# Target attention: value and output projections applied as two per-round matmuls instead of a folded per-head weight, with the epilogue moved to later slots and the u_pad copy issued earlier

A Trainium2 kernel in raw Bass, reviewed for correctness before it was run.

## The reference

~~~python
import numpy as np
import jax
import jax.numpy as jnp
def _softmax(x, axis=-1):
    return jax.nn.softmax(x, axis=axis)
def _gelu(x):
    return jax.nn.gelu(x, approximate=True)
def _silu(x):
    return jax.nn.silu(x)
def _sigmoid(x):
    return jax.nn.sigmoid(x)
def _layernorm(x, axis=-1, eps=1e-05):
    m = jnp.mean(x, axis=axis, keepdims=True)
    v = jnp.var(x, axis=axis, keepdims=True)
    return (x - m) / jnp.sqrt(v + eps)
def _scatter_add(tgt, idx, src, axis=0):
    return tgt.at[idx].add(src)
def _segment_sum(src, seg, n):
    return jax.ops.segment_sum(src, seg, n)
kernel_name = 'mk_rec_standalone_d1_rec_r8_dde62c'
def setup_inputs(seed: int=0):
    np.random.seed(seed)
    _w = jnp.asarray
    def _rec_inputs():
        import jax
        import jax.numpy as jnp
        _rk = jax.random.key(seed)
        r_target_item = -9.80646e-05 + 1.00041 * jax.random.normal(jax.random.fold_in(_rk, 1), (2048, 128), jnp.float32)
        r_history_sequence = -9.97791e-05 + 0.999858 * jax.random.normal(jax.random.fold_in(_rk, 2), (2048, 200, 128), jnp.float32)
        r_mask = jax.random.randint(jax.random.fold_in(_rk, 3), (2048, 200), 0, 2, jnp.int32)
        return (r_target_item, r_history_sequence, r_mask)
    r_target_item, r_history_sequence, r_mask = _rec_inputs()
    def _L0_rec_setup():
        import jax, jax.numpy as jnp
        import numpy as np
        B, S, D = (512, 200, 128)
        A, H = (128, 4)
        HD = A // H
        SCALE = HD ** 0.5
        NEG = -1000000000.0
        key = jax.random.key(seed)
        ks = jax.random.split(key, 7)
        return {'target_item': jax.random.normal(ks[0], (B, D), dtype=jnp.float32), 'history_sequence': jax.random.normal(ks[1], (B, S, D), dtype=jnp.float32), 'mask': jax.random.randint(ks[2], (B, S), 0, 2, dtype=jnp.int32), 'W_q': jax.random.normal(ks[3], (D, A), dtype=jnp.float32) / np.sqrt(D), 'W_k': jax.random.normal(ks[4], (D, A), dtype=jnp.float32) / np.sqrt(D), 'W_v': jax.random.normal(ks[5], (D, A), dtype=jnp.float32) / np.sqrt(D), 'W_o': jax.random.normal(ks[6], (A, D), dtype=jnp.float32) / np.sqrt(A)}
    _L0_rec_all = _L0_rec_setup()
    _L0_rec_in = {k: v for k, v in _L0_rec_all.items() if k in ('W_q', 'W_k', 'W_v', 'W_o')}
    del _L0_rec_all
    return {'r_target_item': r_target_item, 'r_history_sequence': r_history_sequence, 'r_mask': r_mask, 'L0_rec_W_q': _L0_rec_in['W_q'], 'L0_rec_W_k': _L0_rec_in['W_k'], 'L0_rec_W_v': _L0_rec_in['W_v'], 'L0_rec_W_o': _L0_rec_in['W_o']}
def reference(r_target_item, r_history_sequence, r_mask, L0_rec_W_q, L0_rec_W_k, L0_rec_W_v, L0_rec_W_o):
    import jax
    import jax.numpy as jnp
    def _L0_rec_ref(target_item, history_sequence, mask, W_q, W_k, W_v, W_o):
        import jax, jax.numpy as jnp
        import numpy as np
        B, S, D = (512, 200, 128)
        A, H = (128, 4)
        HD = A // H
        SCALE = HD ** 0.5
        NEG = -1000000000.0
        b = target_item.shape[0]
        q = (target_item @ W_q).reshape(b, H, HD)
        k = (history_sequence @ W_k).reshape(b, S, H, HD)
        v = (history_sequence @ W_v).reshape(b, S, H, HD)
        scores = jnp.einsum('bhd,bshd->bhs', q, k) / SCALE
        scores = jnp.where(mask[:, None, :] == 0, NEG, scores)
        attn = jax.nn.softmax(scores, axis=-1)
        out = jnp.einsum('bhs,bshd->bhd', attn, v).reshape(b, A)
        return out @ W_o
    y = _L0_rec_ref(r_target_item, r_history_sequence, r_mask, L0_rec_W_q, L0_rec_W_k, L0_rec_W_v, L0_rec_W_o)
    return y
_drawn_inputs = setup_inputs
def setup_inputs(seed=0):
    import zlib
    import numpy as np
    out = dict(_drawn_inputs(seed))
    spreads = {}
    factors = {}
    for name, (base, spread) in spreads.items():
        noise = np.random.default_rng([zlib.crc32(name.encode()), seed]).standard_normal(out[name].shape)
        drawn = base * np.exp(spread * noise) if base else spread * noise
        out[name] = jnp.asarray(drawn.astype(out[name].dtype))
    for name, factor in factors.items():
        out[name] = (out[name] * factor).astype(out[name].dtype)
    return out
~~~

## The kernel before

This version passed the check below.

~~~python
from contextlib import ExitStack
import concourse.bass as bass
from concourse import mybir
ALU = mybir.AluOpType
ACT = mybir.ActivationFunctionType
F32 = mybir.dt.float32
I32 = mybir.dt.int32
def target_attention(nc, target, history, mask, w_q, w_k, w_v, w_o, out):
    B, S, D = history.shape
    P = 128
    H = 4
    HD = D // H
    HALF = S // 2
    SPLIT = 96
    TILES = 4
    PAIR = 2
    QUAD = 4
    STEP = TILES * PAIR
    STEPS = 4
    GROUPS = 4
    GROUP = STEP * STEPS
    SLOTS = STEPS * GROUPS
    ROUND = GROUP * GROUPS
    ROUNDS = B // ROUND
    BANKS = STEP // 2
    LAG_S = 1
    LAG_C = 6
    TAIL = 7
    NEG = 1e9
    INV_SCALE = float(HD) ** -0.5
    assert D == P and H * GROUP == P and HALF <= P and B % ROUND == 0
    history_v = history.rearrange("b (p t) d -> p b (t d)", t=2)
    with ExitStack() as ctx:
        def sb(name, shape, dt=F32):
            return ctx.enter_context(nc.sbuf_tensor(name, shape, dt))
        def ps(name, shape):
            return ctx.enter_context(nc.psum_tensor(name, shape, F32))
        def sem(name):
            return ctx.enter_context(nc.semaphore(name))
        hist = sb("hist", [P, SLOTS, STEP, 2, D])
        hist_t = [sb(f"hist_t{i}", [P, STEP, S]) for i in range(2)]
        u_pad = [sb(f"u_pad{i}", [P, STEPS, TILES, 32]) for i in range(2)]
        p_pad = [sb(f"p_pad{i}", [P, 2, STEPS // 2, TILES, 32]) for i in range(2)]
        x_sb = sb("x_sb", [P, D])
        x_t = sb("x_t", [P, ROUND])
        u_sb = sb("u_sb", [P, ROUND, H])
        pair_sel = sb("pair_sel", [P, PAIR])
        quad_sel = sb("quad_sel", [P, QUAD])
        sel_sum = sb("sel_sum", [P, PAIR])
        mask_sb = [sb(f"mask{g}", [P, S], I32) for g in range(GROUPS)]
        keep = [sb(f"keep{i}", [P, S]) for i in range(2)]
        fill = [sb(f"fill{i}", [P, S]) for i in range(2)]
        half_score = sb("half_score", [P, S])
        full_score = sb("full_score", [P, S])
        kept = sb("kept", [P, S])
        neg_score = sb("neg_score", [P, S])
        neg_max = sb("neg_max", [P, 1])
        probs = sb("probs", [P, S])
        row_sum = sb("row_sum", [P, 1])
        inv_sum = sb("inv_sum", [P, 1])
        quad_inv = sb("quad_inv", [P, QUAD])
        ctx_part = [sb(f"ctx_part{i}", [P, D]) for i in range(QUAD - 1)]
        ctx_sb = sb("ctx_sb", [P, D])
        ctx_t = sb("ctx_t", [P, H, ROUND])
        out_sb = sb("out_sb", [ROUND, D])
        w_in = sb("w_in", [P, 4, P])
        w_t = sb("w_t", [P, 3, P])
        w_head = sb("w_head", [P, H, 2, P])
        ident = sb("ident", [P, P])
        ps_t = [ps(f"ps_t{q}", [P, 512]) for q in range(BANKS)]
        ps_s = ps("ps_s", [P, 512])
        ps_c = ps("ps_c", [P, 512])
        ps_p = ps("ps_p", [P, 512])
        ps_y = ps("ps_y", [P, 512])
        w_loaded = sem("w_loaded")
        x_loaded = sem("x_loaded")
        hist_loaded = [sem(f"hist_loaded{s}") for s in range(SLOTS)]
        mask_loaded = [sem(f"mask_loaded{g}") for g in range(GROUPS)]
        out_stored = sem("out_stored")
        zeroed = sem("zeroed")
        ident_ready = sem("ident_ready")
        u_pad_zero = sem("u_pad_zero")
        p_pad_zero = sem("p_pad_zero")
        w_t_done = sem("w_t_done")
        w_t_copied = sem("w_t_copied")
        w_head_done = sem("w_head_done")
        w_head_act = sem("w_head_act")
        w_head_dve = sem("w_head_dve")
        x_t_done = sem("x_t_done")
        x_t_copied = sem("x_t_copied")
        u_done = sem("u_done")
        u_copied = sem("u_copied")
        banks_done = sem("banks_done")
        even_copied = sem("even_copied")
        odd_copied = sem("odd_copied")
        u_pad_ready = sem("u_pad_ready")
        fill_ready = sem("fill_ready")
        mask_ready = sem("mask_ready")
        scores_done = sem("scores_done")
        sel_ready = sem("sel_ready")
        half_ready = sem("half_ready")
        scores_read = sem("scores_read")
        kept_ready = sem("kept_ready")
        masked = sem("masked")
        max_ready = sem("max_ready")
        exp_done = sem("exp_done")
        inv_ready = sem("inv_ready")
        probs_t_done = sem("probs_t_done")
        p_pad_ready = sem("p_pad_ready")
        ctx_done = sem("ctx_done")
        quad_inv_ready = sem("quad_inv_ready")
        ctx_part_ready = sem("ctx_part_ready")
        ctx_copied = sem("ctx_copied")
        ctx_t_done = sem("ctx_t_done")
        ctx_t_copied = sem("ctx_t_copied")
        out_done = sem("out_done")
        out_copied = sem("out_copied")
        block = ctx.enter_context(nc.Block())
        def wait(eng, semaphore, rnd, per_round, offset):
            count = rnd * per_round + offset
            if isinstance(rnd, int):
                if count > 0:
                    eng.wait_ge(semaphore, count)
            else:
                assert per_round + offset > 0
                eng.wait_ge(semaphore, count)
        def rounds(eng, one_round):
            one_round(0, range(SLOTS), True, False)
            with eng.Fori(1, ROUNDS) as rnd:
                one_round(rnd, range(SLOTS), False, False)
            one_round(ROUNDS, range(TAIL), False, True)
        def pad_columns(pad, shares, width):
            return bass.AP(pad.tensor, pad.offset,
                           [list(pad.ap[0]), [32 * TILES + width, shares], [32, TILES], [1, width]])
        @block.sync
        def _(sp):
            for n, w in enumerate((w_q, w_k, w_v, w_o)):
                sp.dma_start(w_in[:, n, :], w).then_inc(w_loaded, 16)
            def one_round(rnd, slots, first, tail):
                if tail:
                    return
                wait(sp, x_t_done, rnd, 1, 0)
                sp.dma_start(x_sb[:, :], target[bass.ds(rnd * ROUND, ROUND), :]).then_inc(x_loaded, 16)
                for s in slots:
                    gr, k = divmod(s, STEPS)
                    wait(sp, ctx_done, rnd, SLOTS // 2, s // 2 + 1 - SLOTS // 2)
                    for a, b in ((0, SPLIT), (SPLIT, HALF)):
                        sp.dma_start(
                            hist[a:b, s].rearrange("p b t d -> p b (t d)"),
                            history_v[a:b, bass.ds(rnd * ROUND + s * STEP, STEP), :],
                        ).then_inc(hist_loaded[s], 16)
                    if k == 0:
                        wait(sp, mask_ready, rnd, GROUPS, gr + 1 - GROUPS)
                        rows = mask[bass.ds(rnd * ROUND + gr * GROUP, GROUP), :]
                        sp.dma_start(mask_sb[gr][:, :],
                                     rows.unsqueeze(1).broadcast_to([GROUP, H, S])).then_inc(mask_loaded[gr], 16)
            rounds(sp, one_round)
            sp.wait_ge(out_stored, 16 * ROUNDS)
        @block.gpsimd
        def _(pool):
            pool.memset(ident[:, :], 0.0).then_inc(zeroed, 1)
            pool.wait_ge(zeroed, 1)
            pool.affine_select(out=ident[:, :], in_=ident[:, :], compare_op=ALU.not_equal, fill=1.0,
                               base=0, pattern=[[-1, P]], channel_multiplier=1).then_inc(ident_ready, 1)
            for pad in u_pad:
                pool.memset(pad[:, :, :, :], 0.0).then_inc(u_pad_zero, 1)
            def one_round(rnd, slots, first, tail):
                for s in slots:
                    if (s == 2 * STEPS + 1 or (tail and s == TAIL - 1)) and not first:
                        wait(pool, out_copied, rnd, 1, 0)
                        pool.dma_start(out[bass.ds((rnd - 1) * ROUND, ROUND), :],
                                       out_sb[:, :]).then_inc(out_stored, 16)
            rounds(pool, one_round)
        @block.tensor
        def _(pe):
            pe.wait_ge(ident_ready, 1)
            pe.wait_ge(w_loaded, 64)
            for n in range(3):
                mm = pe.transpose(ps_p[:, n * P:(n + 1) * P], w_in[:, n, :], ident[:, :])
            mm.then_inc(w_t_done, 1)
            pe.wait_ge(w_t_copied, 1)
            for h in range(H):
                rows = slice(h * HD, (h + 1) * HD)
                pe.matmul(ps_t[h][:, 0:P], w_t[rows, 0, :], w_t[rows, 1, :], start=True, stop=True)
                pe.matmul(ps_t[h][:, P:2 * P], w_t[rows, 2, :], w_in[rows, 3, :],
                          start=True, stop=True).then_inc(w_head_done, 1)
            def one_round(rnd, slots, first, tail):
                for s in slots:
                    gr, k = divmod(s, STEPS)
                    if s == 0 and not tail:
                        wait(pe, x_loaded, rnd, 16, 16)
                        wait(pe, ctx_t_copied, rnd, PAIR * GROUPS, -2 * PAIR)
                        pe.transpose(ps_y[:, 0:ROUND], x_sb[:, :], ident[:, :]).then_inc(x_t_done, 1)
                    if not tail:
                        wait(pe, hist_loaded[s], rnd, 32, 32)
                        for q in range(BANKS):
                            if first and s == 0:
                                pe.wait_ge(w_head_act if q % 2 == 0 else w_head_dve, 2)
                            wait(pe, even_copied if q % 2 == 0 else odd_copied, rnd, 2 * SLOTS,
                                 2 * (s - 1) + q // 2 + 1)
                            for j in (2 * q, 2 * q + 1):
                                for t in range(2):
                                    at = (j % 2) * S + t * HALF
                                    mm = pe.transpose(ps_t[q][:, at:at + HALF], hist[0:HALF, s, j, t, :],
                                                      ident[0:HALF, 0:HALF])
                            mm.then_inc(banks_done, 1)
                    if s == 0 and not tail:
                        wait(pe, x_t_copied, rnd, 1, 1)
                        wait(pe, p_pad_ready, rnd, 2 * GROUPS, -2)
                        for h in range(H):
                            mm = pe.matmul(ps_p[:, h * ROUND:(h + 1) * ROUND], w_head[:, h, 0, :],
                                           x_t[:, :], start=True, stop=True)
                        mm.then_inc(u_done, 1)
                    if not (first and s < LAG_S) and not (tail and s >= LAG_S):
                        m = (s - LAG_S) % SLOTS
                        mg, mk = divmod(m, STEPS)
                        wait(pe, even_copied, rnd, 2 * SLOTS, 2 * (s - LAG_S + 1))
                        wait(pe, odd_copied, rnd, 2 * SLOTS, 2 * (s - LAG_S + 1))
                        if mk == 0:
                            wait(pe, u_pad_ready, rnd, GROUPS, mg + 1)
                            wait(pe, scores_read, rnd, GROUPS, mg)
                        for g in range(TILES):
                            mm = pe.matmul(ps_s[32 * g:32 * g + 32, 0:PAIR * S], u_pad[mg % 2][:, mk, g, :],
                                           hist_t[m % 2][:, PAIR * g:PAIR * (g + 1), :],
                                           start=(mk == 0), stop=(mk == STEPS - 1))
                        mm.then_inc(scores_done, 1)
                    if k == 1 and not (first and gr == 0) and not (tail and gr > 0):
                        wait(pe, exp_done, rnd, GROUPS, gr)
                        if gr == 0 and not tail:
                            wait(pe, u_copied, rnd, 1, 1)
                        else:
                            wait(pe, p_pad_ready, rnd, 2 * GROUPS, 2 * (gr - 1))
                        for t in range(2):
                            mm = pe.transpose(ps_p[0:HALF, t * P:(t + 1) * P],
                                              probs[:, t * HALF:(t + 1) * HALF], ident[:, :])
                        mm.then_inc(probs_t_done, 1)
                    if k == 1 and not (first and gr < 2):
                        wait(pe, ctx_copied, rnd, GROUPS, gr - 1)
                        if gr == 0 and not tail:
                            wait(pe, x_t_copied, rnd, 1, 1)
                        elif gr == 2:
                            wait(pe, out_copied, rnd, 1, 0)
                        else:
                            wait(pe, ctx_t_copied, rnd, PAIR * GROUPS, PAIR * (gr - 2))
                        pe.transpose(ps_y[:, P:2 * P], ctx_sb[:, :], ident[:, :]).then_inc(ctx_t_done, 1)
                    if s == STEPS + 2 and not first:
                        wait(pe, ctx_t_copied, rnd, PAIR * GROUPS, 0)
                        for h in range(H):
                            mm = pe.matmul(ps_y[:, 2 * P:3 * P], ctx_t[:, h, :], w_head[:, h, 1, :],
                                           start=(h == 0), stop=(h == H - 1))
                        mm.then_inc(out_done, 1)
                    if s % 2 == 0 and not (first and s < LAG_C) and not (tail and s >= LAG_C):
                        m = (s - LAG_C) % SLOTS
                        mg, mk = divmod(m, STEPS)
                        behind = GROUPS if s < LAG_C else 0
                        if mk == 0:
                            wait(pe, p_pad_ready, rnd, 2 * GROUPS, 2 * (mg + 1 - behind))
                            wait(pe, ctx_copied, rnd, GROUPS, mg - behind)
                        for t in range(2):
                            for g in range(TILES):
                                mm = pe.matmul(ps_c[32 * g:32 * g + 32, :],
                                               p_pad[mg % 2][0:HALF, t, mk // 2, g, :],
                                               hist[0:HALF, m:m + 2, PAIR * g:PAIR * (g + 1), t, :],
                                               start=(mk == 0 and t == 0),
                                               stop=(mk == STEPS - 2 and t == 1))
                        mm.then_inc(ctx_done, 1)
            rounds(pe, one_round)
        @block.scalar
        def _(act):
            act.wait_ge(w_t_done, 1)
            act.copy(w_t[:, :, :], ps_p[:, 0:3 * P].rearrange("p (n c) -> p n c", n=3)).then_inc(w_t_copied, 1)
            for h in (0, 2):
                act.wait_ge(w_head_done, h + 1)
                act.copy(w_head[:, h, :, :],
                         ps_t[h][:, 0:2 * P].rearrange("p (n c) -> p n c", n=2)).then_inc(w_head_act, 1)
            def one_round(rnd, slots, first, tail):
                for s in slots:
                    gr, k = divmod(s, STEPS)
                    if s == 0 and not tail:
                        wait(act, x_t_done, rnd, 1, 1)
                        wait(act, u_done, rnd, 1, 0)
                        act.copy(x_t[:, :], ps_y[:, 0:ROUND]).then_inc(x_t_copied, 1)
                    if not tail:
                        for q in (0, 2):
                            wait(act, banks_done, rnd, BANKS * SLOTS, BANKS * s + q + 1)
                            wait(act, scores_done, rnd, SLOTS, s - 1)
                            act.copy(hist_t[s % 2][:, 2 * q:2 * q + 2, :],
                                     ps_t[q][:, 0:2 * S].rearrange("p (j c) -> p j c", j=2)
                                     ).then_inc(even_copied, 1)
                    if s == 0 and not tail:
                        wait(act, u_done, rnd, 1, 1)
                        wait(act, u_pad_ready, rnd, GROUPS, 0)
                        act.copy(u_sb[:, :, :],
                                 ps_p[:, :].rearrange("p (h b) -> p b h", h=H)).then_inc(u_copied, 1)
                    if k == 0 and not (first and gr == 0) and not (tail and gr > 0):
                        wait(act, max_ready, rnd, GROUPS, gr)
                        wait(act, probs_t_done, rnd, GROUPS, gr - 1)
                        wait(act, inv_ready, rnd, GROUPS, gr - 1)
                        act.activation(probs[:, :], neg_score[:, :], ACT.Exp, bias=neg_max[:, 0:1],
                                       scale=-1.0, accum_out=row_sum[:, 0:1]).then_inc(exp_done, 1)
                    if k == 1 and not (first and gr < 2):
                        g_of = (gr - 2) % GROUPS
                        wait(act, ctx_t_done, rnd, GROUPS, gr - 1)
                        if g_of == 0:
                            wait(act, out_done, rnd, 1, 0)
                        of_group = ctx_t[:, :, g_of * GROUP:(g_of + 1) * GROUP]
                        of_group = of_group.rearrange("p h (k g e) -> p e h g k", g=TILES, e=PAIR)
                        turned = ps_y[:, P:2 * P].rearrange("p (g k e h) -> p e h g k", g=TILES, e=PAIR, h=H)
                        for e in range(PAIR):
                            act.copy(of_group[:, e], turned[:, e]).then_inc(ctx_t_copied, 1)
            rounds(act, one_round)
        @block.vector
        def _(dve):
            for pad in p_pad:
                dve.memset(pad[:, :, :, :, :], 0.0).then_inc(p_pad_zero, 1)
            dve.wait_ge(p_pad_zero, 2)
            dve.wait_ge(u_pad_zero, 2)
            dve.wait_ge(ident_ready, 1)
            dve.tensor_reduce(quad_sel[:, :], ident[:, :].rearrange("p (a c h) -> p c a h", c=QUAD, h=H),
                              mybir.AxisListType.XY, ALU.add).then_inc(sel_ready, 1)
            dve.tensor_reduce(sel_sum[:, :], ident[:, :].rearrange("p (a e h) -> p e a h", e=PAIR, h=H),
                              mybir.AxisListType.XY, ALU.add).then_inc(sel_ready, 1)
            dve.wait_ge(sel_ready, 2)
            dve.tensor_scalar(pair_sel[:, :], sel_sum[:, :], -INV_SCALE, None, ALU.mult).then_inc(sel_ready, 1)
            dve.wait_ge(sel_ready, 3)
            for h in (1, 3):
                dve.wait_ge(w_head_done, h + 1)
                dve.tensor_copy(w_head[:, h, :, :],
                                ps_t[h][:, 0:2 * P].rearrange("p (n c) -> p n c", n=2)
                                ).then_inc(w_head_dve, 1)
            def one_round(rnd, slots, first, tail):
                for s in slots:
                    gr, k = divmod(s, STEPS)
                    if not tail:
                        for q in (1, 3):
                            wait(dve, banks_done, rnd, BANKS * SLOTS, BANKS * s + q + 1)
                            wait(dve, scores_done, rnd, SLOTS, s - 1)
                            dve.tensor_copy(hist_t[s % 2][:, 2 * q:2 * q + 2, :],
                                            ps_t[q][:, 0:2 * S].rearrange("p (j c) -> p j c", j=2)
                                            ).then_inc(odd_copied, 1)
                    if k == 0 and not (first and gr == 0) and not (tail and gr > 0):
                        par = (gr - 1) % 2
                        wait(dve, scores_done, rnd, SLOTS, STEPS * gr)
                        wait(dve, mask_ready, rnd, GROUPS, gr)
                        wait(dve, scores_read, rnd, GROUPS, gr - 1)
                        dve.tensor_scalar(half_score[:, :], ps_s[:, 0:S], pair_sel[:, 0:1], None,
                                          ALU.mult).then_inc(half_ready, 1)
                        wait(dve, kept_ready, rnd, GROUPS, gr - 1)
                        wait(dve, half_ready, rnd, GROUPS, gr)
                        dve.scalar_tensor_tensor(full_score[:, :], ps_s[:, S:2 * S], pair_sel[:, 1:2],
                                                 half_score[:, :], ALU.mult,
                                                 ALU.add).then_inc(scores_read, 1)
                        wait(dve, masked, rnd, GROUPS, gr - 1)
                        wait(dve, scores_read, rnd, GROUPS, gr)
                        dve.tensor_tensor(kept[:, :], full_score[:, :], keep[par][:, :],
                                          ALU.mult).then_inc(kept_ready, 1)
                        wait(dve, exp_done, rnd, GROUPS, gr - 1)
                        wait(dve, kept_ready, rnd, GROUPS, gr)
                        dve.tensor_tensor(neg_score[:, :], kept[:, :], fill[par][:, :],
                                          ALU.add).then_inc(masked, 1)
                        wait(dve, masked, rnd, GROUPS, gr)
                        dve.tensor_reduce(neg_max[:, 0:1], neg_score[:, :], mybir.AxisListType.X,
                                          ALU.min).then_inc(max_ready, 1)
                    if k == 0 and not (first and gr < 2):
                        wait(dve, ctx_part_ready, rnd, GROUPS * (QUAD - 1), (QUAD - 1) * (gr - 2))
                        wait(dve, ctx_copied, rnd, GROUPS, gr - 2)
                        wait(dve, inv_ready, rnd, GROUPS, gr - 1)
                        dve.tensor_scalar(quad_inv[:, :], quad_sel[:, :], inv_sum[:, 0:1], None,
                                          ALU.mult).then_inc(quad_inv_ready, 1)
                        wait(dve, quad_inv_ready, rnd, GROUPS, gr - 1)
                        wait(dve, ctx_done, rnd, SLOTS // 2, STEPS // 2 * (gr - 1))
                        dve.tensor_scalar(ctx_part[0][:, :], ps_c[:, 0:D], quad_inv[:, 0:1], None,
                                          ALU.mult).then_inc(ctx_part_ready, 1)
                        for c in range(1, QUAD):
                            last = c == QUAD - 1
                            if last:
                                wait(dve, ctx_t_done, rnd, GROUPS, gr - 2)
                            wait(dve, ctx_part_ready, rnd, GROUPS * (QUAD - 1), (QUAD - 1) * (gr - 2) + c)
                            dve.scalar_tensor_tensor(
                                (ctx_sb if last else ctx_part[c])[:, :], ps_c[:, c * D:(c + 1) * D],
                                quad_inv[:, c:c + 1], ctx_part[c - 1][:, :], ALU.mult, ALU.add,
                            ).then_inc(ctx_copied if last else ctx_part_ready, 1)
                    if k == 1 and not (first and gr == 0) and not (tail and gr > 0):
                        par = (gr - 1) % 2
                        wait(dve, exp_done, rnd, GROUPS, gr)
                        wait(dve, quad_inv_ready, rnd, GROUPS, gr - 1)
                        dve.reciprocal(inv_sum[:, :], row_sum[:, :]).then_inc(inv_ready, 1)
                        wait(dve, ctx_done, rnd, SLOTS // 2, STEPS // 2 * (gr - 2))
                        wait(dve, probs_t_done, rnd, GROUPS, gr)
                        for t in range(2):
                            dve.tensor_copy(
                                pad_columns(p_pad[par][0:HALF, t], STEPS // 2, 16),
                                ps_p[0:HALF, t * P:(t + 1) * P].rearrange("p (g n c) -> p n g c", g=TILES, c=16),
                            ).then_inc(p_pad_ready, 1)
                    if not tail and (s == 0 or (k == 2 and gr < GROUPS - 1)):
                        ug = 0 if s == 0 else gr + 1
                        wait(dve, scores_done, rnd, SLOTS, STEPS * (ug - 1))
                        if s == 0:
                            wait(dve, u_copied, rnd, 1, 1)
                        dve.tensor_copy(
                            pad_columns(u_pad[ug % 2][:, :, :, :], STEPS, 8),
                            u_sb[:, ug * GROUP:(ug + 1) * GROUP, :].rearrange(
                                "p (k g e) h -> p k g (e h)", g=TILES, e=PAIR),
                        ).then_inc(u_pad_ready, 1)
                    if k == 3 and not tail:
                        wait(dve, max_ready, rnd, GROUPS, gr - 1)
                        wait(dve, mask_loaded[gr], rnd, 16, 16)
                        dve.tensor_scalar(fill[gr % 2][:, :].rearrange("p (t q) -> p t q", t=2),
                                          mask_sb[gr][:, :].rearrange("p (q t) -> p t q", t=2),
                                          0.0, NEG, ALU.is_equal, ALU.mult).then_inc(fill_ready, 1)
                        wait(dve, fill_ready, rnd, GROUPS, gr + 1)
                        dve.tensor_scalar(keep[gr % 2][:, :], fill[gr % 2][:, :], 0.5, None,
                                          ALU.is_lt).then_inc(mask_ready, 1)
                    if s == SLOTS - 1 and not first:
                        wait(dve, out_stored, rnd, 16, 0)
                    if s == STEPS + 2 and not first:
                        wait(dve, out_done, rnd, 1, 0)
                        dve.tensor_copy(out_sb[:, :], ps_y[:, 2 * P:3 * P]).then_inc(out_copied, 1)
            rounds(dve, one_round)
_INS = ["r_target_item", "r_history_sequence", "r_mask",
        "L0_rec_W_q", "L0_rec_W_k", "L0_rec_W_v", "L0_rec_W_o"]
def kernel(**inputs):
    import numpy as np
    import concourse.bacc as bacc
    from concourse.bass_utils import run_bass_kernel_spmd
    nc = bacc.Bacc("TRN2", target_bir_lowering=False, num_devices=1)
    arrays, args = {}, []
    for name in _INS:
        a = np.asarray(inputs[name])
        if name == "r_mask":
            a = a.reshape(-1, 4, 4, 2, a.shape[1]).transpose(0, 2, 1, 3, 4).reshape(a.shape)
        a = np.ascontiguousarray(a)
        arrays[name] = a
        args.append(nc.dram_tensor(name, a.shape, mybir.dt.from_np(a.dtype), kind="ExternalInput").ap())
    out = nc.dram_tensor("out", arrays["r_target_item"].shape, F32, kind="ExternalOutput").ap()
    target_attention(nc, *args, out)
    return run_bass_kernel_spmd(nc, [arrays], core_ids=[0]).results[0]["out"]
~~~

## The change

The kernel stops precomputing `W_v @ W_o` per head. Each round it projects the transposed contexts with `W_v` into four 32-partition strips, copies the result to `values_t`, and multiplies once by `W_o`. The context transpose moves from `k == 1` to `k == 2`, the projections run at slots 7 and 8, and the tail grows to nine slots to hold them. The vector engine also issues the `u_pad` copy ahead of the softmax work, so the next group's score matmuls can start sooner.

~~~diff
--- before.py
+++ after.py
@@ -24,9 +24,9 @@
     ROUNDS = B // ROUND
     BANKS = STEP // 2
     LAG_S = 1
     LAG_C = 6
-    TAIL = 7
+    TAIL = 9
     NEG = 1e9
     INV_SCALE = float(HD) ** -0.5
     assert D == P and H * GROUP == P and HALF <= P and B % ROUND == 0
     history_v = history.rearrange("b (p t) d -> p b (t d)", t=2)
@@ -63,10 +63,11 @@
         ctx_sb = sb("ctx_sb", [P, D])
         ctx_t = sb("ctx_t", [P, H, ROUND])
         out_sb = sb("out_sb", [ROUND, D])
         w_in = sb("w_in", [P, 4, P])
-        w_t = sb("w_t", [P, 3, P])
-        w_head = sb("w_head", [P, H, 2, P])
+        w_t = sb("w_t", [P, 2, P])
+        w_qk = sb("w_qk", [P, H, P])
+        values_t = sb("values_t", [P, ROUND])
         ident = sb("ident", [P, P])
         ps_t = [ps(f"ps_t{q}", [P, 512]) for q in range(BANKS)]
         ps_s = ps("ps_s", [P, 512])
         ps_c = ps("ps_c", [P, 512])
@@ -82,11 +83,11 @@
         u_pad_zero = sem("u_pad_zero")
         p_pad_zero = sem("p_pad_zero")
         w_t_done = sem("w_t_done")
         w_t_copied = sem("w_t_copied")
-        w_head_done = sem("w_head_done")
-        w_head_act = sem("w_head_act")
-        w_head_dve = sem("w_head_dve")
+        w_qk_done = sem("w_qk_done")
+        w_qk_act = sem("w_qk_act")
+        w_qk_dve = sem("w_qk_dve")
         x_t_done = sem("x_t_done")
         x_t_copied = sem("x_t_copied")
         u_done = sem("u_done")
         u_copied = sem("u_copied")
@@ -112,8 +113,10 @@
         ctx_part_ready = sem("ctx_part_ready")
         ctx_copied = sem("ctx_copied")
         ctx_t_done = sem("ctx_t_done")
         ctx_t_copied = sem("ctx_t_copied")
+        values_done = sem("values_done")
+        values_copied = sem("values_copied")
         out_done = sem("out_done")
         out_copied = sem("out_copied")
         block = ctx.enter_context(nc.Block())
         def wait(eng, semaphore, rnd, per_round, offset):
@@ -174,17 +177,16 @@
         @block.tensor
         def _(pe):
             pe.wait_ge(ident_ready, 1)
             pe.wait_ge(w_loaded, 64)
-            for n in range(3):
+            for n in range(2):
                 mm = pe.transpose(ps_p[:, n * P:(n + 1) * P], w_in[:, n, :], ident[:, :])
             mm.then_inc(w_t_done, 1)
             pe.wait_ge(w_t_copied, 1)
             for h in range(H):
                 rows = slice(h * HD, (h + 1) * HD)
-                pe.matmul(ps_t[h][:, 0:P], w_t[rows, 0, :], w_t[rows, 1, :], start=True, stop=True)
-                pe.matmul(ps_t[h][:, P:2 * P], w_t[rows, 2, :], w_in[rows, 3, :],
-                          start=True, stop=True).then_inc(w_head_done, 1)
+                pe.matmul(ps_t[h][:, 0:P], w_t[rows, 0, :], w_t[rows, 1, :],
+                          start=True, stop=True).then_inc(w_qk_done, 1)
             def one_round(rnd, slots, first, tail):
                 for s in slots:
                     gr, k = divmod(s, STEPS)
                     if s == 0 and not tail:
@@ -194,9 +196,9 @@
                     if not tail:
                         wait(pe, hist_loaded[s], rnd, 32, 32)
                         for q in range(BANKS):
                             if first and s == 0:
-                                pe.wait_ge(w_head_act if q % 2 == 0 else w_head_dve, 2)
+                                pe.wait_ge(w_qk_act if q % 2 == 0 else w_qk_dve, 2)
                             wait(pe, even_copied if q % 2 == 0 else odd_copied, rnd, 2 * SLOTS,
                                  2 * (s - 1) + q // 2 + 1)
                             for j in (2 * q, 2 * q + 1):
                                 for t in range(2):
@@ -207,11 +209,31 @@
                     if s == 0 and not tail:
                         wait(pe, x_t_copied, rnd, 1, 1)
                         wait(pe, p_pad_ready, rnd, 2 * GROUPS, -2)
                         for h in range(H):
-                            mm = pe.matmul(ps_p[:, h * ROUND:(h + 1) * ROUND], w_head[:, h, 0, :],
+                            mm = pe.matmul(ps_p[:, h * ROUND:(h + 1) * ROUND], w_qk[:, h, :],
                                            x_t[:, :], start=True, stop=True)
                         mm.then_inc(u_done, 1)
+                    if k == 2 and not (first and gr < 2):
+                        wait(pe, ctx_copied, rnd, GROUPS, gr - 1)
+                        if gr == 0 and not tail:
+                            wait(pe, x_t_copied, rnd, 1, 1)
+                        elif gr == 2:
+                            wait(pe, out_copied, rnd, 1, 0)
+                        else:
+                            wait(pe, ctx_t_copied, rnd, PAIR * GROUPS, PAIR * (gr - 2))
+                        pe.transpose(ps_y[:, P:2 * P], ctx_sb[:, :], ident[:, :]).then_inc(ctx_t_done, 1)
+                    if s == STEPS + 3 and not first:
+                        wait(pe, ctx_t_copied, rnd, PAIR * GROUPS, 0)
+                        for h in range(H):
+                            mm = pe.matmul(ps_y[h * HD:(h + 1) * HD, 2 * P:3 * P],
+                                           w_in[:, 2, h * HD:(h + 1) * HD], ctx_t[:, h, :],
+                                           start=True, stop=True)
+                        mm.then_inc(values_done, 1)
+                    if s == STEPS + 4 and not first:
+                        wait(pe, values_copied, rnd, 1, 0)
+                        pe.matmul(ps_y[:, 3 * P:4 * P], values_t[:, :], w_in[:, 3, :],
+                                  start=True, stop=True).then_inc(out_done, 1)
                     if not (first and s < LAG_S) and not (tail and s >= LAG_S):
                         m = (s - LAG_S) % SLOTS
                         mg, mk = divmod(m, STEPS)
                         wait(pe, even_copied, rnd, 2 * SLOTS, 2 * (s - LAG_S + 1))
@@ -233,23 +255,8 @@
                         for t in range(2):
                             mm = pe.transpose(ps_p[0:HALF, t * P:(t + 1) * P],
                                               probs[:, t * HALF:(t + 1) * HALF], ident[:, :])
                         mm.then_inc(probs_t_done, 1)
-                    if k == 1 and not (first and gr < 2):
-                        wait(pe, ctx_copied, rnd, GROUPS, gr - 1)
-                        if gr == 0 and not tail:
-                            wait(pe, x_t_copied, rnd, 1, 1)
-                        elif gr == 2:
-                            wait(pe, out_copied, rnd, 1, 0)
-                        else:
-                            wait(pe, ctx_t_copied, rnd, PAIR * GROUPS, PAIR * (gr - 2))
-                        pe.transpose(ps_y[:, P:2 * P], ctx_sb[:, :], ident[:, :]).then_inc(ctx_t_done, 1)
-                    if s == STEPS + 2 and not first:
-                        wait(pe, ctx_t_copied, rnd, PAIR * GROUPS, 0)
-                        for h in range(H):
-                            mm = pe.matmul(ps_y[:, 2 * P:3 * P], ctx_t[:, h, :], w_head[:, h, 1, :],
-                                           start=(h == 0), stop=(h == H - 1))
-                        mm.then_inc(out_done, 1)
                     if s % 2 == 0 and not (first and s < LAG_C) and not (tail and s >= LAG_C):
                         m = (s - LAG_C) % SLOTS
                         mg, mk = divmod(m, STEPS)
                         behind = GROUPS if s < LAG_C else 0
@@ -267,13 +274,12 @@
             rounds(pe, one_round)
         @block.scalar
         def _(act):
             act.wait_ge(w_t_done, 1)
-            act.copy(w_t[:, :, :], ps_p[:, 0:3 * P].rearrange("p (n c) -> p n c", n=3)).then_inc(w_t_copied, 1)
+            act.copy(w_t[:, :, :], ps_p[:, 0:2 * P].rearrange("p (n c) -> p n c", n=2)).then_inc(w_t_copied, 1)
             for h in (0, 2):
-                act.wait_ge(w_head_done, h + 1)
-                act.copy(w_head[:, h, :, :],
-                         ps_t[h][:, 0:2 * P].rearrange("p (n c) -> p n c", n=2)).then_inc(w_head_act, 1)
+                act.wait_ge(w_qk_done, h + 1)
+                act.copy(w_qk[:, h, :], ps_t[h][:, 0:P]).then_inc(w_qk_act, 1)
             def one_round(rnd, slots, first, tail):
                 for s in slots:
                     gr, k = divmod(s, STEPS)
                     if s == 0 and not tail:
@@ -297,13 +303,16 @@
                         wait(act, probs_t_done, rnd, GROUPS, gr - 1)
                         wait(act, inv_ready, rnd, GROUPS, gr - 1)
                         act.activation(probs[:, :], neg_score[:, :], ACT.Exp, bias=neg_max[:, 0:1],
                                        scale=-1.0, accum_out=row_sum[:, 0:1]).then_inc(exp_done, 1)
-                    if k == 1 and not (first and gr < 2):
+                    if s == STEPS + 3 and not first:
+                        wait(act, values_done, rnd, 1, 0)
+                        act.copy(values_t[:, :], ps_y[:, 2 * P:3 * P]).then_inc(values_copied, 1)
+                    if k == 2 and not (first and gr < 2):
                         g_of = (gr - 2) % GROUPS
                         wait(act, ctx_t_done, rnd, GROUPS, gr - 1)
                         if g_of == 0:
-                            wait(act, out_done, rnd, 1, 0)
+                            wait(act, values_done, rnd, 1, 0)
                         of_group = ctx_t[:, :, g_of * GROUP:(g_of + 1) * GROUP]
                         of_group = of_group.rearrange("p h (k g e) -> p e h g k", g=TILES, e=PAIR)
                         turned = ps_y[:, P:2 * P].rearrange("p (g k e h) -> p e h g k", g=TILES, e=PAIR, h=H)
                         for e in range(PAIR):
@@ -323,12 +332,10 @@
             dve.wait_ge(sel_ready, 2)
             dve.tensor_scalar(pair_sel[:, :], sel_sum[:, :], -INV_SCALE, None, ALU.mult).then_inc(sel_ready, 1)
             dve.wait_ge(sel_ready, 3)
             for h in (1, 3):
-                dve.wait_ge(w_head_done, h + 1)
-                dve.tensor_copy(w_head[:, h, :, :],
-                                ps_t[h][:, 0:2 * P].rearrange("p (n c) -> p n c", n=2)
-                                ).then_inc(w_head_dve, 1)
+                dve.wait_ge(w_qk_done, h + 1)
+                dve.tensor_copy(w_qk[:, h, :], ps_t[h][:, 0:P]).then_inc(w_qk_dve, 1)
             def one_round(rnd, slots, first, tail):
                 for s in slots:
                     gr, k = divmod(s, STEPS)
                     if not tail:
@@ -337,8 +344,18 @@
                             wait(dve, scores_done, rnd, SLOTS, s - 1)
                             dve.tensor_copy(hist_t[s % 2][:, 2 * q:2 * q + 2, :],
                                             ps_t[q][:, 0:2 * S].rearrange("p (j c) -> p j c", j=2)
                                             ).then_inc(odd_copied, 1)
+                    if not tail and (s == 0 or (k == 2 and gr < GROUPS - 1)):
+                        ug = 0 if s == 0 else gr + 1
+                        wait(dve, scores_done, rnd, SLOTS, STEPS * (ug - 1))
+                        if s == 0:
+                            wait(dve, u_copied, rnd, 1, 1)
+                        dve.tensor_copy(
+                            pad_columns(u_pad[ug % 2][:, :, :, :], STEPS, 8),
+                            u_sb[:, ug * GROUP:(ug + 1) * GROUP, :].rearrange(
+                                "p (k g e) h -> p k g (e h)", g=TILES, e=PAIR),
+                        ).then_inc(u_pad_ready, 1)
                     if k == 0 and not (first and gr == 0) and not (tail and gr > 0):
                         par = (gr - 1) % 2
                         wait(dve, scores_done, rnd, SLOTS, STEPS * gr)
                         wait(dve, mask_ready, rnd, GROUPS, gr)
@@ -360,9 +377,9 @@
                                           ALU.add).then_inc(masked, 1)
                         wait(dve, masked, rnd, GROUPS, gr)
                         dve.tensor_reduce(neg_max[:, 0:1], neg_score[:, :], mybir.AxisListType.X,
                                           ALU.min).then_inc(max_ready, 1)
-                    if k == 0 and not (first and gr < 2):
+                    if k == 0 and not (first and gr < 2) and not (tail and gr > 1):
                         wait(dve, ctx_part_ready, rnd, GROUPS * (QUAD - 1), (QUAD - 1) * (gr - 2))
                         wait(dve, ctx_copied, rnd, GROUPS, gr - 2)
                         wait(dve, inv_ready, rnd, GROUPS, gr - 1)
                         dve.tensor_scalar(quad_inv[:, :], quad_sel[:, :], inv_sum[:, 0:1], None,
@@ -391,18 +408,8 @@
                             dve.tensor_copy(
                                 pad_columns(p_pad[par][0:HALF, t], STEPS // 2, 16),
                                 ps_p[0:HALF, t * P:(t + 1) * P].rearrange("p (g n c) -> p n g c", g=TILES, c=16),
                             ).then_inc(p_pad_ready, 1)
-                    if not tail and (s == 0 or (k == 2 and gr < GROUPS - 1)):
-                        ug = 0 if s == 0 else gr + 1
-                        wait(dve, scores_done, rnd, SLOTS, STEPS * (ug - 1))
-                        if s == 0:
-                            wait(dve, u_copied, rnd, 1, 1)
-                        dve.tensor_copy(
-                            pad_columns(u_pad[ug % 2][:, :, :, :], STEPS, 8),
-                            u_sb[:, ug * GROUP:(ug + 1) * GROUP, :].rearrange(
-                                "p (k g e) h -> p k g (e h)", g=TILES, e=PAIR),
-                        ).then_inc(u_pad_ready, 1)
                     if k == 3 and not tail:
                         wait(dve, max_ready, rnd, GROUPS, gr - 1)
                         wait(dve, mask_loaded[gr], rnd, 16, 16)
                         dve.tensor_scalar(fill[gr % 2][:, :].rearrange("p (t q) -> p t q", t=2),
@@ -412,11 +419,11 @@
                         dve.tensor_scalar(keep[gr % 2][:, :], fill[gr % 2][:, :], 0.5, None,
                                           ALU.is_lt).then_inc(mask_ready, 1)
                     if s == SLOTS - 1 and not first:
                         wait(dve, out_stored, rnd, 16, 0)
-                    if s == STEPS + 2 and not first:
+                    if s == STEPS + 4 and not first:
                         wait(dve, out_done, rnd, 1, 0)
-                        dve.tensor_copy(out_sb[:, :], ps_y[:, 2 * P:3 * P]).then_inc(out_copied, 1)
+                        dve.tensor_copy(out_sb[:, :], ps_y[:, 3 * P:4 * P]).then_inc(out_copied, 1)
             rounds(dve, one_round)
 _INS = ["r_target_item", "r_history_sequence", "r_mask",
         "L0_rec_W_q", "L0_rec_W_k", "L0_rec_W_v", "L0_rec_W_o"]
 def kernel(**inputs):
~~~

## The check

The check is the build for the chip, then a run in the instruction-level simulator with its race detector on. The run must end, and the outputs must be finite and agree with the reference within bounds. The ways it can end:

A. it passes
B. a data race: two accesses to the same memory (SBUF, PSUM or DRAM) that nothing orders, a PSUM bank conflict among them
C. a semaphore race: a wait that different increments can meet, or an increment or clear that is not ordered with a wait and can change what the wait sees
D. deadlock or hang: instructions wait on each other for ever, whether the build finds the cycle, the simulator stops, or the run times out
E. NaN or inf turns up in an output or on the way
F. wrong values: finite, but they differ from the reference by more than the check allows
G. a read of memory that was never written or still holds another tile's data, or an access out of bounds
H. the build refuses the kernel: no space, an operand or instruction that the hardware rules do not allow, or a check of the builder such as low-precision accumulation
I. the chip stops the program with an error

## The review, before the run

**Bank `ps_y` carries the most risk.** TensorE writes it in four column ranges, and ScalarE and VectorE read it. The Trainium skill's PSUM page says two engines on one bank and quadrant collide even at different columns, so every write needs the previous reader finished. In round r ≥ 1:
- Slot 0, x transpose: waits `ctx_t_copied` ≥ 8r−4. Round 0 gives 4 and each later round gives 8, so this covers the slot-14 copies.
- Slot 2, context transpose: waits `x_t_copied` ≥ r+1. The tail takes the `else` branch, 8·16−4 = 124 = 4+15·8.
- Slot 6: waits `ctx_t_copied` ≥ 8r−2, the slot-2 copies.
- Slot 7, values: waits 8r, the slot-6 copies.
- Slot 8, output: waits `values_copied` ≥ r.
- Slot 10: waits `out_copied` ≥ r.
- Slot 14: waits 8r+2.

Each reader waits on its own producer. In round 0 the slot-10 wait has count zero and is skipped. The only earlier reader is the x copy, which TensorE already waited for before the u matmul. The bank is safe.

**Buffers that are used again.**
- `values_t`: the next ScalarE write waits for a later `values_done`. TensorE reaches that matmul only after `out_copied`, hence after the output matmul read the buffer.
- `ctx_t`: group 0 is overwritten at slot 10 after `wait(act, values_done, rnd, 1, 0)`. Groups 1 to 3 follow on ScalarE. `values_done` suffices because only the values matmuls read `ctx_t`.
- `ctx_sb`: the last evacuation step waits `ctx_t_done` ≥ 4r+gr−2, the previous group's transpose.
- `out_sb`: slot 15 waits `out_stored` ≥ 16r before the next slot-8 write.

**The moved `u_pad` copy.** At slot 0 VectorE now blocks on `u_copied` before its softmax work. ScalarE's `u_sb` copy needs `u_done`, slot-0 banks and `u_pad_ready` ≥ 4r. TensorE's u matmul needs `x_t_copied` and `p_pad_ready` ≥ 8r−2, which VectorE gave by slot 13 of the previous round. Nothing there needs slot-0 softmax, so no cycle forms. The `scores_done` ≥ 16r−4 wait still covers the last reader of `u_pad[0]`, m = 11.

**Other possible cycles.** TensorE slot 10 waits on VectorE slot 8, which needs scores, `ctx_done` and `out_done` from TensorE slot 8. TensorE slot 8 waits on ScalarE slot 7, which needs only slot-7 banks, older scores and `values_done`. All edges point backwards.

**Tail, s = 0..8, rnd = 16.**
- `ctx_copied` reaches 63 at slot 0 and 64 at slot 4; the transposes at slots 2 and 6 wait for those values.
- Values run at slot 7 and output at slot 8.
- The new `not (tail and gr > 1)` stops a bogus evacuation at slot 8.
- The store fires once at `s == TAIL - 1`; 15 loop stores plus one give 256 on `out_stored`.

**Setup.** `w_t` shrinks to two planes and only planes 0 and 1 are used. Each `ps_t[h]` has one matmul and one `w_qk_done` increment, matching the h+1 waits. Slot-0 transposes wait for both copies on each side, so `w_qk` is complete before the u matmul.

**Layouts and numerics.** `W_v[:, head]` as stationary operand and `ctx_t[:, h, :]` as moving operand give [32, 128] at partitions 32h. `values_t` is therefore [A, b], and `values_t.T @ W_o` is [b, D]. That equals the folded form up to fp32 rounding. The four `start=True` matmuls hit separate quadrants. Per the same PSUM page, the flag clears bits only in the bank and quadrants written, and no accumulation is open in `ps_y`. The score matmuls already use this output shape. Column 512 ends exactly at the bank edge.

**Build.** The weight buffers shrink in total, PSUM stays at eight banks, two semaphores are added, and every loop wait satisfies `per_round + offset > 0`.

Least trusted place: the slot 6–10 handover on `ps_y`, which closes.

A 92%, B 3%, C 1%, D 2%, E 0.3%, F 1%, G 0.2%, H 0.4%, I 0.1%

Forecast: A

## The result

The version passed the check.

## An earlier try

An earlier version of this change deadlocked:

~~~text
DeadlockException: Deadlock detected!
simulate(): machine quiescent with 6 timeline(s) still parked — deadlock:
  core 0 I-2696: parked on SemWait { wait: SyncWait { sync_type: semaphore, id: 150, ant_name: Some("inv_ready"), wait_mode: sem_ge_imm, wait_value: Some(65), wait_reg: None }, receive_overhead_ns: 7 }
  core 0 I-2698: parked on DeviceAcquire { device: Engine { engine: DVE, component: WAIT_STAGE }, role: OTHER, parts: DeviceParts { mask: 65535, mode: 0 } }
  core 0 I-2709: parked on SemWait { wait: SyncWait { sync_type: semaphore, id: 122, ant_name: Some("out_stored"), wait_mode: sem_ge_imm, wait_value: Some(256), wait_reg: None }, receive_overhead_ns: 0 }
  core 0 I-2715: parked on SemWait { wait: SyncWait { sync_type: semaphore, id: 97, ant_name: Some("barrier_Pool_Activation_PE_DVE_SP_release"), wait_mode: sem_ge_imm, wait_value: Some(1), wait_reg: None }, receive_overhead_ns: 4 }
  core 0 I-2717: parked on SemWait { wait: SyncWait { sync_type: semaphore, id: 97, ant_name: Some("barrier_Pool_Activation_PE_DVE_SP_release"), wait_mode: sem_ge_imm, wait_value: Some(1), wait_reg: None }, receive_overhead_ns: 12 }
[cut]
~~~

From that version to this one:

~~~diff
--- before.py
+++ after.py
@@ -378,7 +378,7 @@
                         wait(dve, masked, rnd, GROUPS, gr)
                         dve.tensor_reduce(neg_max[:, 0:1], neg_score[:, :], mybir.AxisListType.X,
                                           ALU.min).then_inc(max_ready, 1)
-                    if k == 0 and not (first and gr < 2):
+                    if k == 0 and not (first and gr < 2) and not (tail and gr > 1):
                         wait(dve, ctx_part_ready, rnd, GROUPS * (QUAD - 1), (QUAD - 1) * (gr - 2))
                         wait(dve, ctx_copied, rnd, GROUPS, gr - 2)
                         wait(dve, inv_ready, rnd, GROUPS, gr - 1)
~~~

## Why

**The tail guard is the place that evidence decides.** `TAIL = 9` adds slots 7 and 8 to the tail. Slot 8 is `gr = 2`, `k = 0`, so the vector engine's evacuation of `ps_c` becomes reachable a third time in the tail, with no group left to evacuate. With `TAIL = 7` its only tail slots were 0 and 4.

The earlier try lacked `and not (tail and gr > 1)`. At slot 8 with `rnd = 16`, the first waits there are:
- `ctx_part_ready` ≥ 192, met by 64 evacuations of three increments.
- `ctx_copied` ≥ 64, met.
- `inv_ready` ≥ 64 + 1 = 65.

The reciprocal increments `inv_ready` 3 times in round 0, 60 times in rounds 1 to 15, and once in tail slot 1. That is 64 in all.

In code order, the last reciprocal stands at tail slot 1, before the slot-8 wait on the same engine. Nothing after the wait increments the semaphore. This is a count that is never reached, not a cycle.

The tool shows `inv_ready` parked at `Some(65)`. The final `out_copied` increment comes after the evacuation in that slot, so the last store cannot be issued and `out_stored` stays at 240. A wait for `Some(256)`, which in the code only SP makes, is listed as parked. The list is cut, so the Pool wait is inferred from the code. The difference to this version is that one guard, and this version passes.

**`ps_y` handovers.** Several column ranges of one bank pass between engines:
- The values matmuls wait on `wait(pe, ctx_t_copied, rnd, PAIR * GROUPS, 0)`, that is 8r. This equals 4 + 8(r−1) + 4, the slot-6 copies included.
- The output matmul waits on `wait(pe, values_copied, rnd, 1, 0)`.
- The slot-10 transpose waits on `wait(pe, out_copied, rnd, 1, 0)`.

The vector engine reads columns 384 to 511 before that, and a TensorE write of other columns at the same moment would be a bank conflict (not run). In code order the slot-10 history transposes also wait for the vector engine's slot-9 copies, which stand after this read, so the last wait is not the only thing that orders the two.

**`ctx_t` reuse.** Group 0 is rewritten at slot 10 behind `wait(act, values_done, rnd, 1, 0)`. The values matmuls are its only readers now, so `out_done` is no longer needed. The scalar engine already passes the same wait before its slot-7 copy to `values_t`, so the slot-10 one repeats an order that the code already gives.

**Moved `u_pad` copy.** Its relative order changes only at slot 0, where it now precedes the softmax block. Its `u_copied` wait leads back to the u matmul, which needs `p_pad_ready` ≥ 8r − 2. The vector engine has given that by slot 13 of the round before. Had the wait asked for 8r, the needed copy would stand at slot 1 of the same engine, after the blocked instruction, and the kernel would hang (not run).

**Shapes and setup.** Head h writes partitions 32h to 32h+31 of `ps_y`, so `values_t` holds the transposed values and `values_t.T @ W_o` is the output. Each of these four `start=True` matmuls touches its own quadrant, and no accumulation is open in that bank. The u matmul follows waits for two copies on `w_qk_act` and two on `w_qk_dve`, so all four heads are ready.

**Not settled.** The pass does not show the margin on the values, nor whether each wait is necessary. No run above removes any other line.

## On a chip

Only the simulator ran, so timing on a chip and its exact rounding are open. The PSUM page of the Trainium skill says two engines on one bank and quadrant at once raise an error on silicon, so the ordering on `ps_y` matters there too; it rests on the waits in the code, and nothing shown measures it on a chip.

## The review in hindsight

The forecast was right. The step that decided it was the tail walk: "The new `not (tail and gr > 1)` stops a bogus evacuation at slot 8." The earlier try shows exactly that block hanging when the guard is absent. The store count of 256 matches the value SP was parked on in that try.

One real weakness is in the ranking. The review gave least trust to the slot 6–10 handover on `ps_y` and treated the tail guard in one bullet without numbers. Counting `inv_ready` there, 64 increments against a wait of 65, would have shown why the guard is indispensable. It could also have prompted the same count at the other `k == 0` blocks, the softmax block and the `Exp` activation, which already carry `not (tail and gr > 0)`.

## What to carry to other kernels

When a drain loop is lengthened, list every block whose slot condition the new trips make true, decide whether it still has work there, and check that a tail guard stops those that have none. At each one, set the total increments of every semaphore against the wait value at the final round number; here one excess trip asked for one `inv_ready` increment that never came. Then follow what stands after the stuck wait on that engine, since the final copy and store can be lost behind it.
